# A change to a kernel

A Trainium2 kernel in raw Bass. Each change is traced through the code before it is run; then its result is given, and at the end why.

## The inputs

From the reference program:

~~~python
kernel_name = 'mk_gnn_resnorm_d4_gnn_r16_14e615'
~~~

The reference program's inputs, by name, type and shape:

~~~text
x: float32 [3125, 128]
src: int32 [53125]
dst: int32 [53125]
edge_attr_64: float32 [53125, 64]
edge_type_4: int32 [53125]
edge_weight: float32 [53125]
node_type_3: int32 [3125]
L0_gnn_W_R: float32 [4, 256, 128]
L0_gnn_b_R: float32 [4, 128]
L0_gnn_W_Q: float32 [4, 128, 128]
L0_gnn_b_Q: float32 [4, 128]
L0_gnn_W_K: float32 [4, 128, 128]
L0_gnn_b_K: float32 [4, 128]
L0_gnn_W_V: float32 [4, 128, 128]
L0_gnn_b_V: float32 [4, 128]
L0_gnn_a_w: float32 [256, 1]
L0_gnn_a_b: float32 [1]
L1_gnn_W1: float32 [320, 128]
L1_gnn_b1: float32 [128]
L1_gnn_W2: float32 [128, 128]
L1_gnn_b2: float32 [128]
L1_gnn_Wn: float32 [128, 128]
L1_gnn_bn: float32 [128]
L1_gnn_gamma: float32 [128]
L1_gnn_beta: float32 [128]
L2_gnn_global_context: float32 [64]
L2_gnn_Wk: float32 [3, 128, 128]
L2_gnn_Wq: float32 [3, 128, 128]
L2_gnn_Wv: float32 [3, 128, 128]
L2_gnn_rel_att: float32 [8, 16, 16]
L2_gnn_rel_msg: float32 [8, 16, 16]
L2_gnn_rel_pri: float32 [8]
L2_gnn_Wa: float32 [3, 128, 128]
L2_gnn_skip: float32 [3]
L2_gnn_ln_g: float32 [128]
L2_gnn_ln_b: float32 [128]
L2_gnn_film_w: float32 [64, 256]
L2_gnn_film_b: float32 [256]
~~~

## The kernel

This version passes the check below. Parts that the changes do not touch are left out, as marked.

~~~python
from contextlib import ExitStack
import concourse.bass as bass
from concourse import mybir
from concourse.alu_op_type import AluOpType as ALU
ACT = mybir.ActivationFunctionType
AX = mybir.AxisListType
F32 = mybir.dt.float32
I32 = mybir.dt.int32
P = 128
N = 3125
D = 128
E = 53125
J = 4
GE = J * P
Q = -(-E // GE)
# ... lines 16 to 28 left out
BUCKET = 64
NB = -(-(N + 1) // BUCKET)
U = 4
KN = 5
GN = KN * P
NG = -(-N // GN)
CH = 13
NCH = Q // CH
RING = 2 * CH
NODES = NG * GN
# ... lines 39 to 44 left out
READY = [E // N * GN * (g + 1) // GE + 1 for g in range(NG - 1)] + [Q - 1]
SAFE = [E // N * GN * (g + 1) // GE - 3 for g in range(NG - 1)] + [Q - 1]
def build(nc, x, src, dst, edge_attr_64, edge_type_4, edge_weight, node_type_3,
# ... lines 48 to 72 left out
    def sb(name, shape, dt=F32):
        return top.enter_context(nc.sbuf_tensor(name, shape, dt))
# ... lines 75 to 86 left out
    through = sb("through", [H, Q + 2])
# ... lines 88 to 94 left out
    def window_bases(engines, q):
        _, bases = nc.values_load_multi_w_load_instructions(base_sb[0:1, bass.ds(q * J, J)], engines=engines, min_val=0, max_val=N,
                                                            skip_runtime_bounds_check_because="dst is a node")
        return bases
    def lay_out():
        with ExitStack() as ctx:
            def tmp(name, shape, dt=F32):
                return ctx.enter_context(nc.sbuf_tensor(name, shape, dt))
            def sem(name):
                return ctx.enter_context(nc.semaphore(name))
# ... lines 105 to 122 left out
            N_TAB = 6
            ps = [ctx.enter_context(nc.psum_tensor(f"lay_ps{i}", [P, J, Q], F32)) for i in range(N_TAB)]
# ... lines 125 to 129 left out
            with nc.Block() as block:
# ... lines 131 to 194 left out
                def _(dve):
# ... lines 196 to 255 left out
                    for g in range(NG - 1):
                        dve.tensor_scalar(late[:, g:g + 1], rows[0:1, 0, READY[g] + 1:READY[g] + 2], float(GN * (g + 1)), float(GE), ALU.is_lt, ALU.mult).then_inc(reached, 1)
# ... lines 258 to 266 left out
                    for n, to in ((2, src_t), (3, rel_idx), (5, tile_part_t)):
                        dve.wait_ge(turned, n + 1)
                        dve.tensor_copy(to[:, :].rearrange("p (q j) -> p j q", j=J), ps[n][:, :, :]).then_inc(numbers, 1)
# ... lines 270 to 272 left out
                def _(act):
                    for n, to in ((0, w_t), (1, near_t), (4, part_t)):
                        act.wait_ge(turned, n + 1)
                        act.mul(to[:, :].rearrange("p (q j) -> p j q", j=J), ps[n][:, :, :], -1.0 if n == 1 else 1.0).then_inc(copied, 1)
                @block.tensor
                def _(pe):
                    def turn(n, frm):
                        for j in range(J):
                            mm = pe.transpose(ps[n][:, j, :], frm[:, j * P:(j + 1) * P], ident[0:Q, 0:Q])
# ... lines 282 to 286 left out
                    turn(0, w_s)
                    pe.wait_ge(near, 1)
                    turn(1, near_s)
                    pe.wait_ge(keyed, 2)
                    turn(2, src_s)
                    turn(3, idx_s)
# ... lines 293 to 300 left out
                    turn(4, part_s)
                    pe.wait_ge(linked, 3)
                    turn(5, tile_part_s)
# ... lines 304 to 308 left out
    def scope(ctx, tag, slots=2):
        taken = []
        def sem(name):
            taken.append(nc.alloc_semaphore(f"{tag}_{name}"))
# ... lines 313 to 317 left out
        return (lambda name, shape, dt=F32: ctx.enter_context(nc.sbuf_tensor(f"{tag}_{name}", shape, dt)),
                lambda name, shape: ctx.enter_context(nc.psum_tensor(f"{tag}_{name}", shape, F32)),
# ... lines 320 to 356 left out
    def group_base_of(engine, q):
        return nc.values_load(base_sb[0:1, bass.ds(q * J, 1)], engines=[engine], min_val=0, max_val=N,
                              skip_runtime_bounds_check_because="dst is a node")
    def hold(eng, semaphore, count):
        if not (isinstance(count, int) and count <= 0):
            eng.wait_ge(semaphore, count)
    def node_rows(table, g):
        return table[g * GN:(g + 1) * GN, :].rearrange("(a k) f -> a (k f)", k=KN)
    def of_nodes(sums, g, k, step=1, r=0):
        first = (g * GN + k) * step + r
        return sums[:, first:first + (P - 1) * KN * step + 1:KN * step]
# ... lines 368 to 371 left out
    def rel_tables(u_cols, agg, share, parts):
        with ExitStack() as ctx:
# ... lines 374 to 395 left out
            with nc.Block() as block:
# ... lines 397 to 441 left out
                def _(pe):
                    pe.wait_ge(tables_in, 16 * 3)
                    def turn(g):
# ... lines 445 to 457 left out
                    turn(0)
                    for g in range(NG):
                        if g + 1 < NG:
                            turn(g + 1)
# ... lines 462 to 510 left out
    def rel_pass(u_cols, agg, share, parts, ends):
        with ExitStack() as ctx:
            tmp, psum, sem, pair = scope(ctx, "e0")
            GS, SLOTS, WS, KS, SS, AHEAD = 7, CH + 8, 3, 2, 3, CH + 8
# ... lines 515 to 574 left out
            def pe_program(pe, nw):
                def expand(q):
                    for w in range(nw):
                        at = nw * q + w
                        pe.wait_ge(win_in[at % WS], 16 * J * (at // WS + 1))
                        pe.wait_ge(spread_made, at + 1)
                        if w == 0:
                            hold(pe, joined, q - 2)
                        for j in range(J):
                            mm = pe.matmul(ps_r[q % 3][:, j, :], spread[:, at % SS, j * P:(j + 1) * P], window[:, at % WS, j, :],
                                           start=(w == 0 and (nw == 1 or j == 0)), stop=(w == nw - 1), skip_group_check=True)
                        mm.then_inc(expanded, 1)
                def total_up(p):
# ... lines 588 to 608 left out
                def columns(c):
                    pe.wait_ge(soft, SOFT * (c + 1))
                    hold(pe, attn_ready, c)
                    for j in range(J):
                        mm = pe.transpose(ps_b[:, j, :], ex[:, j * P:(j + 1) * P], ident[0:CROWS, 0:CROWS])
                    mm.then_inc(back_turned, 1)
                for t in range(Q + AHEAD + 1):
                    c, late = divmod(t - 3, CH)
                    if t < Q:
                        expand(t)
                    if late == 0 and 1 <= c <= NCH:
                        rows(c - 1)
                    if late == 4 and 1 <= c <= NCH:
                        columns(c - 1)
                    if 0 <= t - AHEAD < Q:
                        total_up(t - AHEAD)
            def act_program(act, nw):
# ... lines 626 to 653 left out
                def exponents(c):
                    act.wait_ge(soft, SOFT * c + 8)
                    act.activation(ex[:, :], ex[:, :], ACT.Exp, scale=-1.0).then_inc(exped, 1)
                def columns(c):
                    act.wait_ge(back_turned, c + 1)
                    hold(act, summed, nw * CH * (c - 1))
                    act.copy(attn[:, c % 2, :, :, :].rearrange("p i j r -> p j i r"),
                             ps_b[:, :, :].rearrange("p j (r i) -> p j i r", i=CH)).then_inc(attn_ready, 1)
                if nw == 1:
                    spread_out(0, 0)
                for t in range(Q + AHEAD + 1):
# ... lines 665 to 673 left out
                    if late == 2 and 1 <= c <= NCH:
                        exponents(c - 1)
                    if late == 4 and 1 <= c <= NCH:
                        columns(c - 1)
# ... lines 678 to 684 left out
            def dve_program(dve, nw):
# ... lines 686 to 697 left out
                def mark(p, w):
# ... lines 699 to 712 left out
                def add(p, w, bases):
                    at = nw * p + w
                    dve.wait_ge(summed, at + 1)
                    dve.nop(nofuse=True)
                    for j in range(J):
                        to = bass.ds(bases[j] * R + w * NEAR_KEYS, NEAR_KEYS)
                        hold(dve, added, J * at + j)
                        dve.tensor_tensor(agg[:, to], agg[:, to], ps_a[at % 2][:, j * TCOLS * R:j * TCOLS * R + NEAR_KEYS], ALU.add).then_inc(added, 1)
                    to = bass.ds(bases[0] + w * REACH, REACH)
                    hold(dve, shared, at)
                    dve.tensor_tensor(share[:, to], share[:, to], ps_a[at % 2][0:R, SHARE:SHARE + REACH], ALU.add).then_inc(shared, 1)
                    if w == 0:
                        strays = ps_a[at % 2][:, 0:SHARE].rearrange("p (j n r) -> p n r j", n=TCOLS, r=R)[:, NEAR:TCOLS, :, :]
                        dve.tensor_reduce(parts[:, 2 * p + 1:2 * p + 3, :], strays, AX.X, ALU.add).then_inc(parted, 1)
# ... lines 727 to 740 left out
                def maxima(c):
# ... lines 742 to 758 left out
                def shares(c):
# ... lines 760 to 764 left out
                def add_all(p):
                    bases = window_bases([dve.engine], p)
                    for w in range(nw):
                        if nw > 1:
                            mark(p, w)
# ... lines 770 to 773 left out
                for t in range(Q + AHEAD + 2):
                    c, late = divmod(t - 3, CH)
                    p = t - AHEAD
                    if 1 <= c <= NCH:
                        for step, work in ((0, scores), (1, maxima), (3, shares)):
                            if late == step:
                                work(c - 1)
                    if nw > 1 and 0 <= p < Q:
                        add_all(p)
                    if nw == 1 and 0 <= p < Q:
                        mark(p, 0)
# ... lines 785 to 925 left out
    def rel_nodes(agg, share, groups, h_joint):
        with ExitStack() as ctx:
# ... lines 928 to 945 left out
            with nc.Block() as block:
# ... lines 947 to 968 left out
                def _(pe):
                    def sums(g):
# ... lines 971 to 979 left out
                    def tables(g):
# ... lines 981 to 983 left out
                        for k in range(KN):
                            turn = pe.transpose(ps_x[:, k, :], x_sb[:, g, k, :], ident[:, :])
                        turn.then_inc(turned, 1)
# ... lines 987 to 994 left out
                    sums(0)
                    for g in range(NG):
                        if g + 1 < NG:
                            sums(g + 1)
# ... lines 999 to 1053 left out
    def messages(agg1, below, bucket):
        with ExitStack() as ctx:
            tmp, psum, sem, pair = scope(ctx, "e1")
            GS, WS, HS = 6, 4, 6
# ... lines 1058 to 1099 left out
            def turns(early):
                steps, at = {}, -1
                for g in range(NG):
                    at = max(READY[g] + 5 if early and g < NG - 1 else Q + 4, at + 1)
                    for part in range(KN + 8):
                        steps[at + part] = (g, part)
                    at += KN + 7
                return [(t, *steps.get(t, (None, None))) for t in range(at + 1)]
# ... lines 1108 to 1169 left out
            def pe_program(pe, nw, early):
# ... lines 1171 to 1224 left out
                def update(g, half):
                    pe.wait_ge(added, nw * (min(READY[g], Q - 1) + 1))
# ... lines 1227 to 1230 left out
                def turn(at):
# ... lines 1232 to 1245 left out
                for t, g, part in turns(early):
# ... lines 1247 to 1263 left out
                    if g is None:
# ... lines 1265 to 1267 left out
                    if 6 <= part < KN + 6:
                        turn(KN * g + part - 6)
                    if 7 <= part < KN + 7:
                        project(KN * g + part - 7)
            def act_program(act, nw, early):
# ... lines 1273 to 1314 left out
                for t, g, part in turns(early):
                    if g is not None:
# ... lines 1317 to 1338 left out
            def dve_program(dve, nw, early):
                def mark(q):
                    hold(dve, a_mm, nw * (q - (HS if nw == 1 else 1) + 1))
                    hold(dve, turned, nw * (q - HS + 1))
                    near = near_t[:, q * J:(q + 1) * J].unsqueeze(2).to_broadcast([P, J, REACH])
                    for w in range(1, nw):
                        dve.tensor_tensor(hot[:, w - 1, :, :], steps_down[:, w * REACH:(w + 1) * REACH].unsqueeze(1).to_broadcast([P, J, REACH]), near, ALU.is_equal)
                    dve.tensor_tensor(mixed[:, q % HS, :, 0:REACH], steps_down[:, 0:REACH].unsqueeze(1).to_broadcast([P, J, REACH]), near, ALU.is_equal).then_inc(marked, 1)
# ... lines 1347 to 1350 left out
                def add(q):
                    base = group_base_of(dve.engine, q)
                    for w in range(nw):
                        at = nw * q + w
                        to = bass.ds(base + w * REACH, REACH)
                        dve.wait_ge(a_mm, at + 1)
                        hold(dve, added, at)
                        dve.tensor_tensor(agg1[:, to], agg1[:, to], ps_a[:, :], ALU.add).then_inc(added, 1)
# ... lines 1359 to 1418 left out
                if nw == 1:
                    mark(0)
                    mark(1)
                for t, g, part in turns(early):
                    if nw == 1:
                        if t + 2 < Q:
                            mark(t + 2)
# ... lines 1426 to 1429 left out
                    elif t < Q:
                        mark(t)
# ... lines 1432 to 1442 left out
                    if g is None:
# ... lines 1444 to 1466 left out
    def head_and_rows(agg2, parts, below, bucket, first_bucket, bucket_base):
        with ExitStack() as ctx:
            tmp, psum, sem, pair = scope(ctx, "e2")
            ROWS = CH * H
            RING, WS = 24, 3
# ... lines 1472 to 1478 stand in the diff
            spread = tmp("spread", [P, 2, GE])
            minus_lane = tmp("minus_lane", [P, P // WIN])
# ... lines 1481 to 1501 left out
            y, u = tmp("y", [P, KN, D]), tmp("u", [P, KN, D])
            stats, mean_var = tmp("stats", [P, KN, 6]), tmp("mean_var", [P, KN, 2])
# ... lines 1504 to 1510 stand in the diff
            rank, row = tmp("rank", [P, 2, TU]), tmp("row", [P, RS, TU], I32)
            starts, ahead = tmp("starts", [P, 2, NB]), tmp("ahead", [P, PIECE, NB])
# ... lines 1513 to 1525 left out
            ps_k = ps_c[:, 0:NB * TU].rearrange("p (b t) -> p b t", t=TU)
# ... lines 1527 to 1533 left out
            win_in, offsets_in, src_in, sent = pair("win_in", WS), pair("offsets_in", WS), pair("src_in", RING), pair("sent", RING)
            own_stored = pair("own_stored", NG)
            prepared, bucketed, scanned, carried, counted, chosen, ranked, placed, tagged, starts_mm, starts_out, based = (sem(n) for n in
                ("prepared", "bucketed", "scanned", "carried", "counted", "chosen", "ranked", "placed", "tagged", "starts_mm", "starts_out", "based"))
            SAID, BASES = 4, 4 * (Q // PIECE)
# ... lines 1539 to 1550 left out
            SOFT, JOIN, N_WEIGHTS, SET_UP = 9, 16, 8, 4
            n_pre = 1 + NT + NT + 2 + NT
            wide_b = lambda a: a[:, :].unsqueeze(1).to_broadcast([P, KN, D])
# ... lines 1554 to 1571 stand in the diff
                row_group = t - first_row(early)
# ... lines 1573 to 1582 stand in the diff
                if before < Q:
                    eng.wait_ge(weighed, before + 1)
                else:
                    eng.wait_ge(sent[v % RING], 16 * J * len(range(Q + (v - Q) % RING, v, RING)))
            def softening(t, lag):
                return SOFT_AT.index(t - lag) if t - lag in SOFT_AT else None
            def pool_program(pool):
                for q in range(Q):
                    hold(pool, weighed, q - RING + 1)
                    pool.nop(nofuse=True)
                    for j in range(J):
                        pool.indirect_dma_start(kv[:, q % RING, j, :], None, kv_table,
                                                bass.IndirectOffsetOnAxis(ap=src_idx[:, q * J + j:q * J + j + 1], axis=0)).then_inc(src_in[q % RING], 16)
                far_spread(pool, lambda nw, gw, early: send_rows(pool, early))
            def send_rows(pool, early):
                number = numbers(early)
                for q in range(Q):
                    slot = (Q + q) % RING
                    pool.wait_ge(taken, number[True, q] + 1)
# ... lines 1602 to 1604 left out
                    for j in range(J):
                        pool.indirect_dma_start(in_order, bass.IndirectOffsetOnAxis(ap=row[:, q // 2 % RS, q % 2 * J + j:q % 2 * J + j + 1], axis=0),
                                                kv[:, slot, j, 0:D + 1], None).then_inc(sent[slot], 16)
                for slot in range(RING):
                    pool.wait_ge(sent[slot], 16 * J * len([q for q in range(Q) if (Q + q) % RING == slot]))
            def sync_program(sp, nw, gw, early):
                def links(c):
                    hold(sp, soft, SOFT * c)
                    for to, frm in ((pen_c, pen_row), (same_c, same_row)):
                        for h in range(H):
                            sp.dma_start(to[h * CH:h * CH + SIZES[c], :], frm[AT[c]:AT[c + 1], :]).then_inc(links_in, 16)
                number = numbers(early)
                def load(rows, q):
                    n = number[rows, q]
# ... lines 1619 to 1638 left out
                    sp.dma_start(types[:, :, :], type_pad[0:NG * GN].rearrange("(g p k) -> p g k", p=P, k=KN)).then_inc(weights_in, 16)
                def store(g):
                    sp.wait_ge(normed2, g + 1)
# ... lines 1642 to 1648 stand in the diff
                    for rows, q in expansions(t, early):
                        load(rows, q)
# ... lines 1651 to 1656 left out
                    for c in range(1, PARTS):
                        if t == AT[c] + min(SIZES[c] - 1, 9):
# ... lines 1659 to 1661 left out
            def pe_program(pe, nw, gw, early):
                number = numbers(early)
                def expand(n):
                    for w in range(nw):
                        at = nw * n + w
                        pe.wait_ge(win_in[at % WS], 16 * (at // WS + 1))
                        pe.wait_ge(spread_made, at + 1)
                        if w == 0:
                            hold(pe, taken, n - 1)
                        for j in range(J):
                            mm = pe.matmul(ps_q[n % 2][:, j, :], spread[0:gw, at % 2, j * P:(j + 1) * P], window[0:gw, at % WS, :],
                                           start=(w == 0 and (nw == 1 or j == 0)), stop=(w == nw - 1), skip_group_check=True)
                        mm.then_inc(expanded, 1)
                def count(u):
                    s = u % 2
                    flat = lambda a: a.rearrange("p b t -> p (b t)")
                    pe.wait_ge(attn_ready, PARTS - 1 if early and u < SAID else PARTS)
                    pe.wait_ge(prepared, 3)
                    pe.wait_ge(carried, u + 1)
# ... lines 1681 to 1692 stand in the diff
                    for w in range(nw):
                        at = nw * p + w
# ... lines 1695 to 1710 left out
                                mm = pe.matmul(to[:, gw:gw + 2], weighted[:, p % 2, j, :], onehot[:, p % 2, j, REACH:REACH + 2], start=(j == 0), stop=(j == J - 1))
                        mm.then_inc(summed, 1)
# ... lines 1713 to 1718 stand in the diff
                        mm = pe.transpose(ps_s[:, j, :], a_now[:, c % 2, j, :], ident[:, :])
                    mm.then_inc(rows_turned, 1)
                def columns(c):
                    pe.wait_ge(soft, SOFT * (c + 1))
                    for j in range(J):
                        mm = pe.transpose(ps_b[:, j, :], ex[:, j * P:(j + 1) * P], ident[0:ROWS, 0:ROWS])
                    mm.then_inc(back_turned, 1)
# ... lines 1726 to 1731 left out
                def turn_parts(g, chunks):
                    W = min(READY[g] + 1, Q) if early else Q
# ... lines 1734 to 1743 left out
                def join(g):
                    W = min(READY[g] + 1, Q) if early else Q
                    pe.wait_ge(step, JOIN * (g + 1))
                    pe.wait_ge(at_nodes, g + 1)
# ... lines 1748 to 1790 stand in the diff
                    act.wait_ge(set_up, SET_UP)
                    act.wait_ge(offsets_in[n % WS], 16 * (n // WS + 1))
# ... lines 1793 to 1798 left out
                def mark(p):
                    hold(act, summed, nw * (p - 1))
                    for j in range(J):
                        far = act.activation(onehot[:, p % 2, j, :], marks[:, :], ACT.Abs, bias=part_t[:, p * J + j:p * J + j + 1], scale=-1.0)
                    far.then_inc(apart_made, 1)
                    act.wait_ge(apart_made, p + 1)
                    act.activation(onehot[:, p % 2, :, :], onehot[:, p % 2, :, :], ACT.Relu, bias=1.0, scale=-1.0).then_inc(marked, 1)
                def tag(q):
                    slot_free(act, Q + q)
                    act.copy(kv[:, (Q + q) % RING, :, D:D + 1], src_t[:, q * J:(q + 1) * J].unsqueeze(2)).then_inc(tagged, 1)
                def exponents(c):
                    act.wait_ge(soft, SOFT * c + 3)
                    act.activation(ex[:, :], ex[:, :], ACT.Exp).then_inc(exped, 1)
                def columns(c):
                    act.wait_ge(back_turned, c + 1)
                    hold(act, weighed, AT[max(c - 1, 0)])
                    act.copy(attn[:, c % 2, :, :].rearrange("p i (j h) -> p j i h", h=H),
                             ps_b[:, :, :].rearrange("p j (h i) -> p j i h", h=H)).then_inc(attn_ready, 1)
                def join_exponents(g):
                    W = min(READY[g] + 1, Q) if early else Q
# ... lines 1819 to 1828 left out
                if nw == 1:
                    spread_out(0)
# ... lines 1831 to 1846 stand in the diff
                        if t + 1 in totals:
                            mark(totals[t + 1])
                    else:
                        for p in ps:
# ... lines 1851 to 1856 stand in the diff
            def dve_program(dve, nw, gw, early):
                number = numbers(early)
                def weigh_row(q):
                    n = number[True, q]
                    dve.wait_ge(expanded, nw * (n + 1))
                    slot_free(dve, Q + q)
                    dve.tensor_tensor(kv[:, (Q + q) % RING, :, 0:D], ps_q[n % 2][:, :, :],
                                      w_t[:, q * J:(q + 1) * J].unsqueeze(2).to_broadcast([P, J, D]), ALU.mult).then_inc(taken, 1)
                def mark(u):
                    s = u % 2
                    hold(dve, counted, u - 1)
                    hold(dve, chosen, u - 1)
                    dve.tensor_tensor(inside[:, s, :, :], iota[:, 0:NB].unsqueeze(2).to_broadcast([P, NB, TU]),
                                      bucket[:, u * TU:(u + 1) * TU].unsqueeze(1).to_broadcast([P, NB, TU]), ALU.is_equal).then_inc(bucketed, 1)
                    dve.wait_ge(bucketed, u + 1)
                    hold(dve, carried, u)
                    dve.tensor_tensor_scan(tally[:, s, :, :].rearrange("p b t -> p (b t)"), renew[:, :, :].rearrange("p b t -> p (b t)"),
# ... lines 1874 to 1879 stand in the diff
                    hold(dve, ranked, u)
                    dve.tensor_tensor(picked[:, :, :], ps_k, inside[:, u % 2, :, :], ALU.mult).then_inc(chosen, 1)
                    dve.wait_ge(chosen, u + 1)
# ... lines 1883 to 1891 stand in the diff
                    at = 2 * b
                    hold(dve, based, at)
                    if b == 0:
                        dve.wait_ge(pads_stored, 16 * 4)
                    dve.tensor_tensor(ahead[:, :, :], starts[:, side, :].unsqueeze(1).to_broadcast([P, PIECE, NB]),
                                      iota[:, n * PIECE:(n + 1) * PIECE].unsqueeze(2).to_broadcast([P, PIECE, NB]), ALU.is_le).then_inc(based, 1)
                    dve.wait_ge(based, at + 1)
                    dve.tensor_reduce((last if side else first)[:, n * PIECE:(n + 1) * PIECE], ahead[:, :, :], AX.X, ALU.add).then_inc(based, 1)
                def bases():
                    dve.wait_ge(based, BASES)
                    dve.tensor_tensor(last[:, :], last[:, :], first[:, :], ALU.subtract).then_inc(based, 1)
                    for g in range(NG - 1):
                        dve.tensor_scalar(late_at[:, g:g + 1], first[0:1, READY[g] + 1:READY[g] + 2], float(GN // BUCKET * (g + 1) + 1), float(GE),
# ... lines 1905 to 1913 left out
                def score(q):
                    c, i = chunk_of[q]
                    n = number[False, q]
                    dve.wait_ge(expanded, nw * (n + 1))
                    dve.wait_ge(src_in[q % RING], 16 * J * (q // RING + 1))
                    hold(dve, reduced, q)
                    dve.tensor_tensor(kv[:, q % RING, :, 0:D], kv[:, q % RING, :, 0:D], ps_q[n % 2][:, :, :], ALU.mult).then_inc(taken, 1)
                    dve.wait_ge(taken, n + 1)
                    hold(dve, rows_turned, c - 1)
                    dve.tensor_reduce(a_now[:, c % 2, :, i:(H - 1) * CH + i + 1:CH], kv[:, q % RING, :, 0:D].rearrange("p j (h o) -> p j h o", o=DH), AX.X, ALU.add).then_inc(reduced, 1)
                def weigh(p):
                    c, i = chunk_of[p]
                    dve.wait_ge(attn_ready, c + 1)
                    hold(dve, summed, nw * (p - 1))
                    dve.tensor_tensor(weighted[:, p % 2, :, :].rearrange("p j (h o) -> p j h o", o=DH),
                                      kv[:, p % RING, :, D:2 * D].rearrange("p j (h o) -> p j h o", o=DH),
                                      attn[:, c % 2, i, :].rearrange("p (j h) -> p j h", h=H).unsqueeze(3).to_broadcast([P, J, H, DH]),
                                      ALU.mult).then_inc(weighed, 1)
# ... lines 1932 to 1945 left out
                def maxima(c):
# ... lines 1947 to 1958 left out
                def sums(c):
# ... lines 1960 to 1966 left out
                def shares(c):
# ... lines 1968 to 1974 left out
                def take_ends(c):
                    dve.wait_ge(ends_mm, c + 1)
                    dve.tensor_copy(ends[:, :, AT[c]:AT[c + 1]], ps_e[:, :, 0:SIZES[c]]).then_inc(ends_out, 1)
# ... lines 1978 to 1994 left out
                def join_maxima(g):
                    at = JOIN * g
                    W = min(READY[g] + 1, Q) if early else Q
                    W2 = 2 * W
                    dve.wait_ge(ends_out, chunk_of[W - 1][0] + 1)
# ... lines 2000 to 2012 left out
                def join_shares(g):
                    at = JOIN * g
                    W = min(READY[g] + 1, Q) if early else Q
# ... lines 2016 to 2034 left out
                def join_parts(g):
                    at = JOIN * g
                    W = min(READY[g] + 1, Q) if early else Q
# ... lines 2038 to 2045 left out
                def join_add(g):
                    dve.wait_ge(added, nw * (min(READY[g] + 1, Q) if early else Q))
# ... lines 2048 to 2051 left out
                def own_part(g):
                    hold(dve, again, g)
                    dve.tensor_tensor(u[:, :, :], x_sb[:, g, :, :], wide_b(own), ALU.mult).then_inc(own_made, 1)
                    dve.wait_ge(own_made, 2 * g + 1)
                    dve.tensor_tensor(u[:, :, :], u[:, :, :], wide_b(shift), ALU.add).then_inc(own_made, 1)
                    hold(dve, normed2, g)
# ... lines 2058 to 2071 stand in the diff
                    dve.wait_ge(aggr, g + 1)
                    for k in range(KN):
# ... lines 2074 to 2128 left out
                dve.tensor_tensor(head_of[:, :], mine_of[:, :], below_of[:, :], ALU.mult).then_inc(set_up, 1)
                dve.tensor_reduce(place_of[:, :], matches, AX.X, ALU.add).then_inc(set_up, 1)
                dve.wait_ge(set_up, SET_UP)
# ... lines 2132 to 2168 stand in the diff
                    if t == 3:
                        set_links()
# ... lines 2171 to 2174 left out
                    if t == 9:
# ... lines 2176 to 2178 left out
                        dve.wait_ge(prepared, 2)
                        dve.memset(renew[:, :, 0:1], 0.0).then_inc(prepared, 1)
# ... lines 2181 to 2199 stand in the diff
                    pool_program(pool)
                @block.sync
# ... lines 2202 to 2212 left out
    def last_nodes(first_bucket, bucket_base):
        with ExitStack() as ctx:
            tmp, psum, sem, pair = scope(ctx, "n3")
            RS, HS, SIDE = 3, 4, 2 * BUCKET
            PER = 4
            rows = tmp("rows", [P, RS, PER, J, D + 1])
            apart, onehot = tmp("apart", [P, 2, PER, J]), tmp("onehot", [P, HS, J, SIDE])
            distance = tmp("distance", [P, J, SIDE])
            sums = tmp("sums", [P, NODES + GE])
# ... lines 2222 to 2226 left out
            rows_in = pair("rows_in", RS)
# ... lines 2228 to 2232 left out
            def turns(early):
                steps, at = {}, -1
                for g in range(NG):
                    at = max(READY[g] + 3 if early and g < NG - 1 else Q + 2, at + 1)
                    for part in range(4):
                        steps[at + part] = (g, part)
                    at += 3
                return [(t, *steps.get(t, (None, None))) for t in range(at + 1)]
# ... lines 2241 to 2244 left out
            def sync_program(sp, nw, early):
                def load(c):
                    hold(sp, summed, nw * PER * (c - RS + 1))
                    sp.dma_start(rows[:, c % RS, :, :, :].rearrange("p g j f -> p g (j f)"),
                                 in_order[c * PER * GE:(c + 1) * PER * GE, :].rearrange("(g p j) f -> p g (j f)", p=P, j=J)).then_inc(rows_in[c % RS], 16)
# ... lines 2250 to 2255 left out
                for t, g, part in turns(early):
                    if part == 3:
                        late[t + RS * PER] = g
# ... lines 2259 to 2266 left out
            def pe_program(pe, nw, early):
                def total_up(q):
                    for w in range(nw):
                        at = nw * q + w
                        by_v, by_s = marks_of(q, nw)
                        if by_scalar(q, nw):
                            pe.wait_ge(marked_a, by_s + 1)
                        else:
                            pe.wait_ge(marked, by_v + w + 1)
                        hold(pe, added, at - 1)
                        for j in range(J):
                            mm = pe.matmul(ps_a[at % 2][:, :], rows[:, q // PER % RS, q % PER, j, 0:D], onehot[:, at % HS, j, :], start=(j == 0), stop=(j == J - 1))
                        mm.then_inc(summed, 1)
                def update(g):
                    pe.wait_ge(added, nw * (min(READY[g], Q - 1) + 1))
                    hold(pe, mixed, g - 1)
                    for k in range(KN):
                        mm = pe.matmul(ps_n[g % 2][:, k, :], of_nodes(sums, g, k), ident[:, :], start=True, stop=True)
                    mm.then_inc(n_mm, 1)
                for t, g, part in turns(early):
                    if t < Q:
                        total_up(t)
                    if part == 0:
                        update(g)
            def act_program(act, nw, early):
                def mark(q):
                    by_s = marks_of(q, nw)[1]
                    c = q // PER
                    act.wait_ge(shifted, c + 1)
                    hold(act, marked_a, by_s)
                    for j in range(J):
                        far = act.activation(distance[:, j, :], iota[:, 0:SIDE], ACT.Abs, bias=apart[:, c % 2, q % PER, j:j + 1], scale=-1.0)
                    far.then_inc(distant, 1)
                    hold(act, summed, q - HS + 1)
                    act.wait_ge(distant, by_s + 1)
                    act.activation(onehot[:, q % HS, :, :], distance[:, :, :], ACT.Relu, bias=1.0, scale=-1.0).then_inc(marked_a, 1)
# ... lines 2303 to 2309 left out
                for t, g, part in turns(early):
# ... lines 2311 to 2314 left out
                    if t < Q and by_scalar(t, nw):
                        mark(t)
            def dve_program(dve, nw, early):
                def shift(c):
                    dve.wait_ge(rows_in[c % RS], 16 * (c // RS + 1))
                    hold(dve, summed, nw * PER * (c - 1))
                    dve.tensor_tensor(apart[:, c % 2, :, :], rows[:, c % RS, :, :, D],
                                      first_bucket[:, c * PER:(c + 1) * PER].unsqueeze(2).to_broadcast([P, PER, J]), ALU.subtract).then_inc(shifted, 1)
                def mark(q, w):
                    at = nw * q + w
                    c = q // PER
                    dve.wait_ge(shifted, c + 1)
                    hold(dve, summed, at - HS + 1)
                    dve.tensor_tensor(onehot[:, at % HS, :, :], iota[:, 0:SIDE].unsqueeze(1).to_broadcast([P, J, SIDE]),
                                      apart[:, c % 2, q % PER, :].unsqueeze(2).to_broadcast([P, J, SIDE]), ALU.is_equal).then_inc(marked, 1)
                def add(q, w, base):
                    at = nw * q + w
                    to = bass.ds(base + w * SIDE, SIDE)
                    dve.wait_ge(summed, at + 1)
                    hold(dve, added, at)
                    dve.tensor_tensor(sums[:, to], sums[:, to], ps_a[at % 2][:, :], ALU.add).then_inc(added, 1)
                def base_of(q):
                    return nc.values_load(bucket_base[0:1, q:q + 1], engines=[dve.engine], min_val=0, max_val=(NB - 1) * BUCKET,
                                          skip_runtime_bounds_check_because="src is a node")
# ... lines 2339 to 2355 left out
                dve.memset(sums[:, :], 0.0).then_inc(cleared, 1)
                dve.wait_ge(cleared, 1)
                if nw == 1:
                    shift(0)
                    mark(0, 0)
                    mark(1, 0)
                for t, g, part in turns(early):
                    if nw > 1 and t < Q:
# ... lines 2364 to 2366 left out
                        for w in range(nw):
# ... lines 2368 to 2371 left out
                            mark(t, w)
                            add(t, w, base)
                    if nw == 1 and t + 2 < Q:
                        if (t + 2) % PER == 0:
                            shift((t + 2) // PER)
                        if not by_scalar(t + 2, nw):
                            mark(t + 2, 0)
# ... lines 2379 to 2437 left out
~~~

## The check

Each version is built for the chip and then run in the instruction-level simulator with its race detector on. The run must end, and the outputs must be finite and agree with the reference within bounds. A version can fail by a data race, a semaphore race, a deadlock, NaN or inf, wrong values, a read of memory that it has not written, or a refusal by the build. The simulator fills memory that was never written with NaN and refuses most reads of bytes that still belong to an earlier tile.

## Change 1, to the kernel above

~~~diff
--- before.py
+++ after.py
@@ -1472,7 +1472,8 @@
             SIZES = [CH] * NCH
             PARTS = len(SIZES)
             AT = [sum(SIZES[:c]) for c in range(PARTS + 1)]
-            SOFT_AT = [AT[c + 1] + 1 for c in range(PARTS)]
+            SOFT_AT = [AT[c + 1] for c in range(PARTS)]
+            NODE_STEPS = 17
             chunk_of = [(c, i) for c in range(PARTS) for i in range(SIZES[c])]
             kv = tmp("kv", [P, RING, J, 2 * D])
             offsets, window = tmp("offsets", [P, WS, GE]), tmp("window", [P, WS, D])
@@ -1504,7 +1505,7 @@
             var_eps, root, inverse = (tmp(n, [P, KN]) for n in ("var_eps", "root", "inverse"))
             stats2, mean_var2 = tmp("stats2", [P, KN, 6]), tmp("mean_var2", [P, KN, 2])
             var_eps2, root2, inverse2 = (tmp(n, [P, KN]) for n in ("var_eps2", "root2", "inverse2"))
-            TU, RS, PIECE = 2 * J, 4, 4
+            TU, RS, PIECE = 2 * J, 6, 4
             minus_after, renew = tmp("minus_after", [P, P]), tmp("renew", [P, NB, TU])
             inside, tally = tmp("inside", [P, 2, NB, TU]), tmp("tally", [P, 2, NB, TU])
             carry, picked = tmp("carry", [P, 2, NB]), tmp("picked", [P, NB, TU])
@@ -1554,18 +1555,17 @@
             flat = lambda a: a.rearrange("h q n -> h (q n)")
             total_at = []
             for p in range(Q):
-                total_at.append(max(SOFT_AT[chunk_of[p][0]] + 4, total_at[-1] + 1 if total_at else 0))
+                total_at.append(max(SOFT_AT[chunk_of[p][0]] + 5, total_at[-1] + 1 if total_at else 0))
             totals = dict(zip(total_at, range(Q)))
             def first_row(early):
-                return Q - 2 if early else total_at[Q - 1] + 2 + 7 * NG
+                return Q - 2 if early else total_at[Q - 1] + 2 + NODE_STEPS * NG
             def turns(early):
                 steps, at = {}, -1
                 for g in range(NG):
-                    at = max(total_at[READY[g] if early else Q - 1] + 2, SOFT_AT[PARTS - 1] + 4 if early and g == NG - 2 else 0, at + 1)
-                    stride = 2 if early else 1
-                    for part in range(7):
-                        steps[at + stride * part] = (g, part)
-                    at += stride * 6
+                    at = max(total_at[READY[g] if early else Q - 1] + 2, at + 1)
+                    for part in range(NODE_STEPS):
+                        steps[at + part] = (g, part)
+                    at += NODE_STEPS - 1
                 end = max(at, first_row(early) + Q + 1)
                 return [(t, [totals[t]] if t in totals else [], *steps.get(t, (None, None))) for t in range(end + 1)]
             def expansions(t, early):
@@ -1573,10 +1573,13 @@
                 return ([(False, t)] if 0 <= t < Q else []) + ([(True, row_group)] if 0 <= row_group < Q else [])
             def numbers(early):
                 return {which: n for n, which in enumerate(x for t in range(first_row(early) + Q) for x in expansions(t, early))}
+            counts = {Q - 5 + turn: turn for turn in range(SAID)}
+            for turn in range(SAID, Q // 2):
+                counts[max(SOFT_AT[PARTS - 1] + 5 + turn - SAID, first_row(True) + 2 * turn - 6)] = turn
             def count_of(t, early):
                 s0 = first_row(early)
-                if early and t < s0 + 2 * SAID:
-                    return t - (Q - 4) if 0 <= t - (Q - 4) < SAID else None
+                if early:
+                    return counts.get(t)
                 return (t - s0) // 2 if t >= s0 and (t - s0) % 2 == 0 and (t - s0) // 2 < Q // 2 else None
             def slot_free(eng, v):
                 before = v - RING
@@ -1642,7 +1645,7 @@
                     sp.dma_start(node_rows(x_last, g), x_sb[:, g, :, :].rearrange("p k f -> p (k f)")).then_inc(own_stored[g], 16)
                 late = {}
                 for t, ps, g, part in turns(early):
-                    if part == 6:
+                    if part == NODE_STEPS - 1:
                         late[t + (6 if early else 1)] = g
                     if t in late:
                         store(late.pop(t))
@@ -1681,12 +1684,10 @@
                     pe.wait_ge(scanned, u + 1)
                     pe.wait_ge(bucketed, u + 1)
                     hold(pe, chosen, u)
-                    hold(pe, starts_out, 1 if u > 5 else 0)
                     pe.matmul(flat(ps_k), minus_after[:, :], flat(inside[:, s, :, :]), start=True, stop=False)
                     pe.matmul(flat(ps_k), ones[:, :], flat(tally[:, s, :, :]), start=False, stop=False)
                     pe.matmul(ps_k, ones[:, :], carry[:, s, :].unsqueeze(2).to_broadcast([P, NB, TU]), start=False, stop=True).then_inc(counted, 1)
                 def bucket_starts():
-                    pe.wait_ge(chosen, 6)
                     pe.matmul(ps_c[:, 0:NB], ones[:, :], below[:, :], start=True, stop=True).then_inc(starts_mm, 1)
                 def total_up(p):
                     pe.wait_ge(weighed, p + 1)
@@ -1713,6 +1714,7 @@
                 def rows(c):
                     pe.wait_ge(reduced, AT[c + 1])
                     hold(pe, attn_ready, c)
+                    pe.wait_ge(starts_out, 1)
                     if early and c == PARTS - 1:
                         pe.wait_ge(chosen, SAID)
                     for j in range(J):
@@ -1748,43 +1750,43 @@
                     hold(pe, blended, NT * KN * g)
                     for n in range(2):
                         pe.matmul(ps_n[n][:, 0:GN // 2], joint[0:W, :], at_node[0:W, n * (GN // 2):(n + 1) * (GN // 2)], start=True, stop=True).then_inc(joint_mm, 1)
-                def products(g):
+                def products(g, a):
                     pe.wait_ge(joined, 2 * (g + 1))
-                    for k in range(KN):
+                    for k in range(a, min(a + 2, KN)):
                         hold(pe, blended, NT * (KN * g + k - 1))
                         pe.matmul(ps_n[k % 2][:, 0:NT * D], of_nodes(agg2, g, k), wa[:, :, :].rearrange("f t c -> f (t c)"), start=True, stop=True).then_inc(h_mm, 1)
                 blocks = 0
                 chunks = 0
                 for t, ps, g, part in turns(early):
+                    for which in expansions(t, early):
+                        expand(number[which])
+                    for p in ps:
+                        total_up(p)
                     c = softening(t, 0)
                     if c is not None:
                         rows(c)
-                    c = softening(t, 3)
+                    c = softening(t, 4)
                     if c is not None:
                         columns(c)
                         lay_ends(c, blocks)
                         chunks = c + 1
-                    for which in expansions(t, early):
-                        expand(number[which])
-                    for p in ps:
-                        total_up(p)
                     turn = count_of(t, early)
                     if turn is not None:
                         count(turn)
-                    if t == first_row(early) + 11:
+                    if t == 10:
                         bucket_starts()
                     if t == 8:
                         pe.wait_ge(weights_in, 16 * N_WEIGHTS)
                         pe.wait_ge(pre, 1)
                         pe.matmul(ps_n[0][:, 0:2 * D], context_all, film_w, start=True, stop=True).then_inc(film_mm, 1)
                         pe.wait_ge(pre, n_pre + 4)
-                    if part == 2:
+                    if part == 3:
                         turn_parts(g, chunks)
                         blocks = g + 1
-                    if part == 3:
+                    if part == 5:
                         join(g)
-                    if part == 4:
-                        products(g)
+                    if part in (7, 9, 11):
+                        products(g, part - 7)
             def act_program(act, nw, gw, early):
                 number = numbers(early)
                 def spread_out(n):
@@ -1831,16 +1833,10 @@
                 for t, ps, g, part in turns(early):
                     if part == 1:
                         join_exponents(g)
-                    if part == 5:
+                    if part == 13:
                         first_root(g)
-                    if part == 6:
+                    if part == 15:
                         second_root(g)
-                    c = softening(t, 1)
-                    if c is not None:
-                        exponents(c)
-                    c = softening(t, 3)
-                    if c is not None:
-                        columns(c)
                     for which in expansions(t + 1 if nw == 1 else t, early):
                         spread_out(number[which])
                     if nw == 1:
@@ -1851,6 +1847,12 @@
                             mark(p)
                     if 0 <= t - first_row(early) < Q:
                         tag(t - first_row(early))
+                    c = softening(t, 1)
+                    if c is not None:
+                        exponents(c)
+                    c = softening(t, 4)
+                    if c is not None:
+                        columns(c)
                     if t == 6:
                         act.wait_ge(weights_in, 16 * N_WEIGHTS)
                         act.activation(alpha[:, :], skip[:, :], ACT.Sigmoid).then_inc(sig, 1)
@@ -1874,6 +1876,7 @@
                                            inside[:, s, :, :].rearrange("p b t -> p (b t)"), 0.0, ALU.mult, ALU.add).then_inc(scanned, 1)
                     dve.wait_ge(scanned, u + 1)
                     dve.wait_ge(carried, u + 1)
+                    hold(dve, counted, u)
                     dve.tensor_tensor(carry[:, (u + 1) % 2, :], carry[:, s, :], tally[:, s, :, TU - 1], ALU.add).then_inc(carried, 1)
                 def place(u):
                     dve.wait_ge(counted, u + 1)
@@ -1883,9 +1886,8 @@
                     hold(dve, placed, u - 1)
                     dve.tensor_reduce(rank[:, u % 2, :], picked[:, :, :].rearrange("p b t -> p t b"), AX.X, ALU.add).then_inc(ranked, 1)
                     dve.wait_ge(ranked, u + 1)
-                    for q in (2 * (u - RS), 2 * (u - RS) + 1):
-                        if q >= 0:
-                            dve.wait_ge(sent[(Q + q) % RING], 16 * J * (q // RING + 1))
+                    for q in range(max(2 * (u - RS), 0), 2 * (u - RS) + 2):
+                        dve.wait_ge(sent[(Q + q) % RING], 16 * J * (q // RING + 1))
                     dve.tensor_copy(row[:, u % RS, :], rank[:, u % 2, :]).then_inc(placed, 1)
                 def base_piece(b):
                     n, side = divmod(b, 2)
@@ -2058,14 +2060,16 @@
                     for k in range(KN):
                         kp = dve.tensor_scalar(y[:, k, :], x_sb[:, g, k, :], keep[:, g * KN + k:g * KN + k + 1], None, ALU.mult)
                     kp.then_inc(kept, 1)
-                def blend(g):
+                def blend(g, a):
                     dve.wait_ge(kept, g + 1)
-                    for k in range(KN):
+                    for k in range(a, min(a + 2, KN)):
                         dve.wait_ge(h_mm, KN * g + k + 1)
                         for n in range(NT):
                             hold(dve, blended, NT * (KN * g + k) + n)
                             dve.scalar_tensor_tensor(out=y[:, k, :], in0=ps_n[k % 2][:, n * D:(n + 1) * D], scalar=mask[:, n, g * KN + k:g * KN + k + 1],
                                                      in1=y[:, k, :], op0=ALU.mult, op1=ALU.add).then_inc(blended, 1)
+                    if a + 2 < KN:
+                        return
                     dve.wait_ge(blended, NT * KN * (g + 1))
                     stats_of(dve, y[:, :, :], stats[:, :, :], mean_var[:, :, :], var_eps[:, :], stat, aggr, eps, g + 1)
                 def norm(g):
@@ -2132,37 +2136,31 @@
                 dve.wait_ge(cleared, 3)
                 waiting = []
                 for t, ps, g, part in turns(early):
-                    for p in waiting:
-                        add(p)
-                    waiting = []
+                    for p in ps:
+                        weigh(p)
                     for rows, q in expansions(t - 1 if nw == 1 else t, early):
                         (weigh_row if rows else score)(q)
-                    turn = count_of(t - 1, early)
+                    for p in waiting if nw == 1 else ps:
+                        add(p)
+                    waiting = ps
+                    turn = count_of(t, early)
                     if turn is not None:
-                        place(turn)
-                    if t == first_row(early) + 12:
+                        mark(turn)
+                    if t == 11:
                         dve.wait_ge(starts_mm, 1)
                         for way in range(2):
                             out_to = dve.tensor_scalar(starts[:, way, :], ps_c[:, 0:NB], float(-way * (GE - 1)), 1.0 / GE, ALU.add, ALU.mult)
                         out_to.then_inc(starts_out, 1)
                         dve.wait_ge(starts_out, 1)
-                    turn = count_of(t, early)
-                    if turn is not None:
-                        mark(turn)
-                    if 0 <= t - first_row(early) - 14 < 2 * (Q // PIECE):
-                        base_piece(t - first_row(early) - 14)
-                    if t == first_row(early) + 14 + 2 * (Q // PIECE):
+                    piece = t - first_row(early) - 44
+                    if 0 <= piece < 2 * (Q // PIECE):
+                        base_piece(piece)
+                    if piece == 2 * (Q // PIECE):
                         bases()
-                    for p in ps:
-                        weigh(p)
-                        if nw > 1:
-                            add(p)
-                        else:
-                            waiting.append(p)
-                    c = softening(t, 3)
+                    c = softening(t, 5)
                     if c is not None:
                         take_ends(c)
-                    for lag, work in ((0, maxima), (1, sums), (2, shares)):
+                    for lag, work in ((1, maxima), (2, sums), (3, shares)):
                         c = softening(t, lag)
                         if c is not None:
                             work(c)
@@ -2181,19 +2179,22 @@
                         dve.wait_ge(prepared, 3)
                     if part == 0:
                         join_maxima(g)
-                    if part == 1:
+                    if part == 2:
                         join_shares(g)
-                    if part == 2:
+                    if part == 4:
                         join_parts(g)
-                    if part == 3:
+                    if part == 6:
                         join_add(g)
                         own_part(g)
-                    if part == 4:
-                        blend(g)
-                    if part == 5:
+                    if part in (8, 10, 12):
+                        blend(g, part - 8)
+                    if part == 14:
                         norm(g)
-                    if part == 6:
+                    if part == 16:
                         norm_again(g)
+                    turn = count_of(t - 1, early)
+                    if turn is not None:
+                        place(turn)
             with nc.Block() as block:
                 @block.gpsimd
                 def _(pool):
~~~

### Trace

1. The diff, hunk by hunk.
 - SOFT_AT loses its +1; NODE_STEPS = 17.
 - `row` gets RS 6 for 4.
 - total_at lag is 5; `first_row`, `turns` and `count_of` are rescheduled; the g == NG-2 clamp goes.
 - SP stores after part 16.
 - PE: `count` loses its starts_out hold, `bucket_starts` loses its wait on chosen and moves to t == 10, `rows` gains a wait on starts_out, `products` is split, and the order and lags change.
 - ACT: roots at parts 13 and 15; exponents and columns go last.
 - DVE: `mark` gains `hold(dve, counted, u)`, the sent loop is rewritten, `blend` is split, `place` goes to the end, and base pieces start 44 turns in.

2. Constants. Q = 104, NG = 5, NB = 49, PARTS = 8, SOFT_AT = 13, 26, ..., 104. total_at[p] = p + 18, so p = 0 is at 18, p = 13 at 31, p = 103 at 121. READY = 22, 43, 64, 86, 103. Early groups start at 42, 63, 84, 106, 123 and end at 58, 79, 100, 122, 139, with no overlap. The last early turn is 207. Late: first_row = 121 + 2 + 85 = 208, and the end is 313.

3. Scores and softmax. For nw == 1, score(12) runs on DVE at t = 13; PE rows(0) at t = 13 waits reduced 13, after expand(13), which needs taken 12 only. Maxima at 14, exponents at 14 (after soft +3), sums 15, shares 16, PE and ACT columns 17, weigh(0) 18. Each consumer is at or after its producer. Last chunk: rows 104, columns 108, take_ends 109, weigh(91) 109. Reuse of attn by columns(c) waits weighed AT[c-1], reached at DVE turn 13c + 4, while columns is at 13c + 17. No cycle.

4. DVE now runs weigh(p), score, then add(p-1). weigh(p) needs summed p-1, that is total_up(p-2), two turns old. For nw > 1, add(p) needs PE total_up(p) in the same turn; PE puts it after expand, and expand needs only older `taken` values. ACT issues spread_out and mark before exponents. At t = 102 two expansions have n = 102 and 103; n = 103 holds taken 102, met by score(101). Order holds.

5. Counting. `counts` gives 99..102 for turns 0..3; turn 4 gives max(109, 104) = 109, turn 9 gives 114, turn 10 gives 116, turn 51 gives 198, all distinct. The last place is at 199, before 207. Question: with `place` after `mark`, does mark(u) overwrite carry[(u+1)%2] while count(u-1) reads it? The old order had place(u-1) first, waiting counted u. The new `hold(dve, counted, u)` supplies exactly that. inside and tally reuse needs counted u-1 and chosen u-1; place(u-2) has been issued one turn earlier. Closed.

6. Cycle check: PE count(u) at t holds chosen u, given by place(u-1) at the end of DVE turn t at the latest. Between DVE mark(u) and that point, the printed PE inputs are from t-1, or from expand, total_up and rows, which PE issues before count in the same turn. At 109, take_ends(7) needs lay_ends(7) from 108; turn_parts(3) is PE part 3 at 109, after count(4), and join_parts is DVE 110. No cycle.

7. The shared counting bank. rows(7) at 104 waits chosen 4; place(3) is at DVE 103. count(0) at 99 waits attn_ready 7, from ACT columns(6) at 95. count(4) at 109 waits attn_ready 8, from 108. rows(0) at 13 now waits starts_out 1, released at DVE 11 after starts_mm from PE 10. Later counts follow rows(0) on PE, so the deleted holds are covered: the read of ps_c by DVE is complete before any later PE write there.

8. Does `bucket_starts` read something unready at t = 10? It reads `below`, a parameter made by an earlier phase, and `ones`. The removed wait on chosen 6 sat behind count's `prepared, 3`. Who writes `ones` is in the omitted part; it does not appear in the printed tmp declarations beside minus_after and renew. No failure can be shown; a residual risk remains.

9. `row` ring. place(u) overwrites row[u % 6] and waits for sends up to 2u-11. For u = 6, rows 0 and 1: weighed by 104, place at 112. For u = 51, row 91: weighed at 194, tagged at 193, place at 199. The new range starts at max(2(u-6), 0) and is empty for u < 6. The count 16*J*(q//24+1) fits slot (104+q)%24, and the next send to that slot needs place(u+6) at the earliest, so no extra increment can satisfy the wait. The Trainium skill's DMA page says only the full count means the data landed; here each of the four DMAs adds 16, and the full 64 per use is awaited.

10. kv reuse. weigh_row(0) at 103 needs weighed 81, from turn 98; weigh_row(24) at 127 needs send 0, whose place(0) is at 100. For q = 2u+24 the turn is 127+2u against place 97+2u. It holds through the last row.

11. Nodes. turn_parts 3, join_parts 4, join 5, join_add 6, products 7, 9, 11, blend 8, 10, 12. Slices give k = 0,1 / 2,3 / 4. products k = 2 holds blended of k = 0, done at part 8. The early return of blend skips stats until a = 4, when NT*KN*(g+1) is met. Root 13, norm 14, root 15, norm_again 16. SP stores at t+6 early, the last at 145.

12. Removed clamp: g = 3 starts at 106. join_maxima needs ends_out of chunk 6, taken at 96. g = 4 needs chunk 7, taken at 109, and starts at 123. Adds still running target later windows, as READY demands. The waits inside turn_parts and lay_ends are left out; the printed order puts lay_ends(7) before turn_parts(3), with take_ends(7) able to run.

13. Base pieces run 146..197 with bases at 198 early, and 252..303 with 304 late, inside both ends; `starts` dates from turn 11. `row` grows by 64 bytes a partition.

14. Weighing: the riskiest new access is the carry write ahead of `place`, closed by `hold(dve, counted, u)`; next is the ps_c use at t = 10, closed against later writers by the starts_out wait in `rows`. The origin of `ones` stays unseen. The forecast is a pass.

Verdict before the run: it passes the check (chance of passing: 77 in 100).

### Result

The version passed the check. It also gave the right result on a Trainium2 chip.

## Why change 1 passed

A near version failed with a data race:

~~~text
RaceCondition: Single-core race (core 0)
WRITE(e2_carry) without proper synchronization with prior op READ(e2_carry) which is PE instruction #4424, but this WRITE is only synchronized with PE instructions through #4421.
Prior Instruction I-170464 :  PE Matmult out=[dt.float32@e2_ps_c_set:[[512, 128], [1, 392]]] in=[dt.float32@e2_carry_set:[[98, 128], [1, 49], [0, 8]], dt.float32@ones_set:[[128, 128], [1, 128]]] start_tensor_calc=False stop_tensor_calc=True tile_size=(128, 128) tile_position=(0, 0)  update:S[e2_counted]++1
[cut]
~~~

From that version to this one:

~~~diff
--- before.py
+++ after.py
@@ -1877,4 +1877,5 @@
                     dve.wait_ge(scanned, u + 1)
                     dve.wait_ge(carried, u + 1)
+                    hold(dve, counted, u)
                     dve.tensor_tensor(carry[:, (u + 1) % 2, :], carry[:, s, :], tally[:, s, :, TU - 1], ALU.add).then_inc(carried, 1)
                 def place(u):
~~~

The change moves `place` from before `mark` to the end of the DVE turn. Where counts come in consecutive turns, `mark(u)` now precedes `place(u-1)`. `mark(u)` writes `carry[:, (u + 1) % 2, :]`, the half that the third matmul of `count(u-1)` reads.

The other wait on `counted` in `mark` is only `hold(dve, counted, u - 1)`, which covers `count(u-2)`. In the passing kernel `place(u-1)` ran first, and its `dve.wait_ge(counted, u + 1)`, which in `place(u-1)` waits for `counted` to reach u, protected the write. Here the added `hold(dve, counted, u)` stands directly before the write. It cannot close a cycle: `count(u-1)` needs `chosen` only up to u-1, which `place(u-2)` gives in an earlier turn.

The near version differs by that line alone. Its message names the pair: a WRITE of `e2_carry` against a PE Matmult that reads it as [0, 8] broadcast and raises `e2_counted`. The write was synchronized only through PE #4421, short of #4424. PE #4424 fits the closing matmul of `count(u-1)`, the one that raises `counted`. PE #4421 is likely the last matmul of the `total_up` that PE issues just before that count and that the DVE's `add` has already waited for. It cannot be the end of `count(u-2)`, because an `expand` of four matmuls stands between two counts. The message does not give u.

The deciding rule, that a DVE write over bytes PE still reads needs a wait on PE's completion, is what the message enforces. The overview skill page says engines synchronize only through semaphores.

The trace in hindsight. The forecast was right, and step 5 decided it: it named the write, its reader, the lost wait in `place` and the line that replaces it.

Step 10 is false where it sets rows 2u+24 "against place 97+2u". That holds only at u = 3 and from u = 9 on: u = 0 to 2 are placed at 100+u, and u = 4 to 8 at 106+u, so 110 for u = 4. The row turns, 127 and 135, are still later.

Step 8 left the writer of `ones` open. The message prints it as `ones_set` without the `e2_` prefix, so it likely dates from outside this phase; the pass settles that its read at turn 10 was accepted. Steps 6, 7, 11 and 12 lean partly on left-out lines, such as `turn_parts` and `lay_ends`.

To carry over. When a step that waits on another engine's counter is moved behind a step that overwrites what that engine reads, check whether the overwriting step still has a wait covering the latest read, not the one before it.
